# A change to a kernel

A Trainium2 kernel in raw Bass. Each change is traced through the code before it is run; then its result is given, and at the end why.

## The inputs

From the reference program:

~~~python
kernel_name = 'mk_adaln_d1_jaxref_r8_b6ec93'
~~~

The reference program's inputs, by name, type and shape:

~~~text
L0_attn_x: float32 [1, 2048, 128]
L0_attn_Wq: float32 [128, 1024]
L0_attn_bq: float32 [1024]
L0_attn_Wk: float32 [128, 256]
L0_attn_bk: float32 [256]
L0_attn_Wv: float32 [128, 256]
L0_attn_bv: float32 [256]
L0_attn_Wo: float32 [1024, 128]
L0_attn_bo: float32 [128]
L0_ffn_gate: float32 [128, 8]
L0_ffn_experts_w1: float32 [8, 128, 512]
L0_ffn_experts_w2: float32 [8, 512, 128]
L0_ffn_experts_w3: float32 [8, 128, 512]
L0_c: float32 [1, 128]
L0_wmod: float32 [128, 768]
~~~

## The kernel

This version passes the check below. Parts that the changes do not touch are left out, as marked.

~~~python
from contextlib import ExitStack
import numpy as np
import concourse.bass as bass
from concourse import mybir
ALU = mybir.AluOpType
ACT = mybir.ActivationFunctionType
AX = mybir.AxisListType
F32 = mybir.dt.float32
F32R = mybir.dt.float32r
BF16 = mybir.dt.bfloat16
P = 128
BANK = 512
HEAD = 64
HALF = HEAD // 2
LN_EPS = 1e-5
GATE_FLOOR = 0.25
MASKED = -1e30
ROPE_BASE = 10000.0
def rotary_tables(tokens):
    inv_freq = (1.0 / np.float32(ROPE_BASE) ** (np.arange(0, HEAD, 2, dtype=np.float32) / np.float32(HEAD)))
    angle = np.arange(tokens, dtype=np.float32)[:, None] * inv_freq.astype(np.float32)[None, :]
    cos, sin = np.cos(angle).astype(np.float32), np.sin(angle).astype(np.float32)
    return cos, np.concatenate([-sin, sin], 1)
def constants(tokens):
    cos, sin = rotary_tables(tokens)
    row, col = np.arange(P)[:, None], np.arange(P)[None, :]
    return {
        "k_cos": cos,
        "k_sin": sin,
        "k_ident": np.eye(P, dtype=np.float32),
        "k_causal": np.stack([np.where(col <= row, 0.0, MASKED), np.where(row <= col, 0.0, MASKED)], 1)
        .astype(np.float32),
    }
def block_kernel(nc, x_in, Wq, bq, Wk, bk, Wv, bv, Wo, bo, gate, w1, w2, w3, c, wmod,
                 cos, sin, ident_in, causal_in, out):
    T, E = x_in.shape[1], x_in.shape[2]
    GROUPS = Wk.shape[1] // HEAD
    QH = Wq.shape[1] // HEAD // GROUPS
    PAIRS = QH // 2
    TILES = T // P
    QK = (QH + 1) * HEAD
    QKV = QK + HEAD
    NX, INNER = w1.shape[0], w1.shape[2]
    IT = INNER // P
    TB = BANK // P
    SCORE_BANKS, RING_BANKS = 2, 4
    CHUNKS = TILES // TB
    SCALE = float(HEAD) ** -0.5
    assert E == P and SCALE == 0.125 and QH == 4
    PAIR_STEPS = range(CHUNKS * PAIRS)
    N_J = CHUNKS * PAIRS
    def weight(x):
        if x[0] in ("s", "max"):
            _, J, m, t, b = x if x[0] == "max" else (x[0], x[1], x[4], x[3], x[2])
            part = 1.0 if b < J % N_J // PAIRS else ((t + 1) if x[0] == "max" else (TB - t)) / TB
            return part * (3.78 if x[0] == "max" else 2.0)
        return {"pv": 2.1, "qmax": 1.5, "proj": 3.0, "low": 3.0, "qk": 3.5, "poolsum": 0.01, "maxed": 0.25,
                "diagsum": 3.3, "quadsum": 0.01, "sum": 2.8, "rowsum": 12.6, "norm": 2.8, "modulation": 0.0,
                "out": 8.0}[x[0]]
    def maxima(J, m):
        return [("max", J, m, t, b) for t in range(TB) for b in range(J % N_J // PAIRS + 1)] + [("maxed", J, m)]
    def max_steps(J):
        first, second = maxima(J, 0), maxima(J, 1)
        return first + second[:3] + [("qmax", J, 0)] + second[3:]
    def parts(ch):
        i = ch * TB
        return [("proj", i), ("proj", i + 1), ("low", i), ("proj", i + 2), ("low", i + 1), ("proj", i + 3),
                ("low", i + 2), ("low", i + 3)]
    def turned(ch):
        return [("qk", ch * TB + t) for t in range(TB)]
    def tail_steps(J):
        steps = [("sum", J, m, piece) for m in range(2) for piece in range(3)]
        steps += [("rowsum", J), ("norm", J)]
        return steps + ([("out", J // PAIRS)] if J % PAIRS == PAIRS - 1 else [])
    def diag_steps(J):
        if J // PAIRS == CHUNKS - 1:
            return [("diagsum", J, m, part) for m in range(2) for part in range(2)]
        return [("poolsum", J, m, J // PAIRS) for m in range(2)]
    main = []
    starts, pending = [], []
    for J in PAIR_STEPS:
        starts.append(len(main))
        for q in range(J // PAIRS + 1):
            for r in range(TB):
                main += [("s", J, q, r, 0), ("s", J, q, r, 1)] + pending
                if r == 0 and q > 1:
                    if q < CHUNKS - 1:
                        main += [("poolsum", J, m, q - 1) for m in range(2)]
                    else:
                        main += [("quadsum", J, m, part) for m in range(2) for part in range(4)]
                pending = [("pv", J, q, r)]
    starts.append(len(main))
    before = np.cumsum([0.0] + [weight(x) for x in main])
    begin = [float(before[k]) for k in starts]
    begin.append(begin[-1] + 30.0)
    def place(items, lo, hi):
        at = [begin[int(x)] + (x % 1) * (begin[int(x) + 1] - begin[int(x)]) for x in (lo, hi)]
        ends = np.cumsum([weight(x) for x in items])
        return [(at[0] + (at[1] - at[0]) * float(end - weight(x) / 2) / float(ends[-1]), x)
                for x, end in zip(items, ends)]
    def merge(*placed):
        return [x for _, x in sorted((y for items in placed for y in items), key=lambda y: y[0])]
    end = N_J
    side = [
# ... lines 105 to 112 left out
        place([("qmax", end, 1)], 7.71, 7.79),
        place(turned(CHUNKS + 1), 8.0, 8.36), place([("qmax", end + 1, m) for m in range(2)], 8.4, 8.7),
        place(diag_steps(5), 6.05, 6.1), place(tail_steps(5), 6.22, 6.84),
        place(diag_steps(6) + tail_steps(6), 7.0, 7.48),
        place(tail_steps(-1), 0.02, 1.1), place(diag_steps(7), 8.01, 8.38),
    ] + [place([("qmax", J, 1)], J - 0.03, J - 0.02) for J in range(2, N_J)]\
      + [place(diag_steps(J), J + 1.02, J + 1.1) for J in range(5)]\
      + [place(tail_steps(J), J + 1.36, J + 2.02) for J in range(5)]
    closing = tail_steps(-1)
    body = [("values",)] + merge([(float(b), x) for b, x in zip(before, main)], [(begin[end], x) for x in pending],
                                 *side)
    lead_in = []
    maxima_first = max_steps(end) + [("qmax", end, 1)] + max_steps(end + 1) + [("qmax", end + 1, 1)]
# ... lines 126 to 156 left out
        def emptied(self, key):
            n = self.slot_at[key]
            return self.engine_of[n], self.engine_of[:n + 1].count(self.engine_of[n])
    QUADS = 7
# ... lines 161 to 167 left out
    def acc_quad(J, m):
        J = J % N_J
        return quad_of[J, m, max(J // PAIRS - 1, 0)] % QUADS
    assert len(quad_owner) % QUADS == 0
    with ExitStack() as ctx:
        def sb(name, shape, dt=F32):
            return ctx.enter_context(nc.sbuf_tensor(name, shape, dt))
        def sem(name):
            return ctx.enter_context(nc.semaphore(name))
        PS = ctx.enter_context(nc.psum_tensor("PS", [P, 8, BANK], F32))
        SCORES, RING, AV = 0, 2, 6
        ident = sb("ident", [P, P])
        ident16 = sb("ident16", [P, P], BF16)
        causal16 = sb("causal16", [P, 2, P], BF16)
        cos_sb = sb("cos_sb", [P, TILES, HALF])
        sin_sb = sb("sin_sb", [P, TILES, HEAD])
        wqkv = sb("wqkv", [P, GROUPS + 1, QKV])
# ... lines 185 to 191 left out
        XA = sb("XA", [P, TILES, E])
# ... lines 193 to 202 left out
        q_max = sb("q_max", [P, 2, TB, QH, P], F32R)
        QT = sb("QT", [P, 2, QH, BANK], F32R)
        QMT = sb("QMT", [P, QH, BANK], F32R)
        KT = sb("KT", [P, 2, T], F32R)
        V = sb("V", [P, TILES, HEAD])
        V_next = sb("V_next", [P, 2 * TB, HEAD])
        part_max = sb("part_max", [P, TB, CHUNKS])
# ... lines 210 to 213 left out
        full = sb("full", [P, QUADS, TB, BANK])
        diag = sb("diag", [P, 2, TB, BANK])
        X = full[:, 0].rearrange("p a b -> p (a b)").rearrange("p (i e) -> p i e", e=E)
        normed = [full[:, n].rearrange("p a b -> p (a b)").rearrange("p (i e) -> p i e", e=E)
                  for n in (3, 0)]
        wmod_sb = full[:, 1].rearrange("p a b -> p (a b)")[:, 0:6 * E]
        causal = full[:, 2, 0, 0:2 * P].rearrange("p (a b) -> p a b", b=P)
        silu_c, bo_sb, gate_bo = (full[:, 2, 1, n * P:(n + 1) * P] for n in range(3))
        gate_abs, gate_sign = (full[:, 2, 2, n * 2 * E:(n + 1) * 2 * E].rearrange("p (a b) -> p a b", b=E)
                               for n in range(2))
        hidden = full[:, 1:3]
# ... lines 225 to 233 left out
            .rearrange("p (t a b) -> p t a b", a=NX, b=NX)
        logits, rank, tok_w = (full[:, 5, 3, n * TILES * NX:(n + 1) * TILES * NX]
                               .rearrange("p (t x) -> p t x", x=NX) for n in range(3))
        best = sb("best", [P, TILES])
        tok_sum = sb("tok_sum", [P, TILES])
        tok_wT = sb("tok_wT", [P, NX, TILES])
        ld_x, ld_mod, ld_const, ld_attn = (
            sem("ld_x"), sem("ld_mod"), sem("ld_const"), sem("ld_attn"))
# ... lines 242 to 245 left out
        q_scaled, masks_ready, modcol_ready = sem("q_scaled"), sem("masks_ready"), sem("modcol_ready")
        proj_added, pool_chain, rotated_ready, pool_added = (
            sem("proj_added"), sem("pool_chain"), sem("rotated_ready"), sem("pool_added"))
        ring_filled, ring_act, ring_dve, vector_chain = (
            sem("ring_filled"), sem("ring_act"), sem("ring_dve"), sem("vector_chain"))
        max_ready, scores_ready, probs_ready, pv_done = (
            sem("max_ready"), sem("scores_ready"), sem("probs_ready"), sem("pv_done"))
        diag_added, sum_ready, attn_ready = sem("diag_added"), sem("sum_ready"), sem("attn_ready")
        quad_added = sem("quad_added")
        engine_through, group_go, pads_ready, values_ready = (
            sem("engine_through"), sem("group_go"), sem("pads_ready"), sem("values_ready"))
# ... lines 257 to 265 left out
        POOL_OPS = 4
        def loop_sems(n):
            k = n.number
            return [
                (proj_added, k.get("proj", 0)), (pool_chain, POOL_OPS * k.get("proj", 0)),
                (rotated_ready, k.get("proj", 0)), (pool_added, k.get("poolsum", 0)),
                (diag_added, k.get("diagsum", 0) // 2),
                (quad_added, k.get("quadsum", 0) // TB),
                (ring_filled, len(n.engine_of)), (ring_act, n.engine_of.count("act")),
                (ring_dve, n.engine_of.count("dve")), (vector_chain, n.vector_links),
# ... lines 276 to 282 left out
        NORM_PASSES = [(0, range(CHUNKS)), (1, range(CHUNKS - 1)), (1, range(CHUNKS - 1, CHUNKS))]
        def tiles_of(chunks):
            return slice(chunks[0] * TB, (chunks[-1] + 1) * TB)
        UNITS = CHUNKS * IT
# ... lines 287 to 297 left out
            def load_expert(e, b):
                sp.dma_start(w1_sb[:, b, :], w1[bass.ds(e, 1)].rearrange("o h i -> h (o i)")).then_inc(ld_w[b], 16)
                sp.dma_start(w3_sb[:, b, :], w3[bass.ds(e, 1)].rearrange("o h i -> h (o i)")).then_inc(ld_w[b], 16)
                sp.dma_start(w2_sb[:, b, :, :], w2[bass.ds(e, 1)].rearrange("o (t p) h -> p (o t) h", p=P))\
                  .then_inc(ld_w[b], 16)
            def end_walk(n):
                for s, count in loop_sems(n):
                    if count:
                        sp.wait_ge(s, count)
                sp.wait_ge(engine_through, 4)
                for s, count in loop_sems(n):
                    if count:
                        sp.sem_clear(s)
                sp.sem_clear(engine_through)
                sp.sem_inc(group_go, 1)
# ... lines 313 to 328 left out
        def _(pool):
            chain = [0]
            def link(ins):
                chain[0] += 1
                ins.then_inc(pool_chain, 1)
                return chain[0]
# ... lines 335 to 345 left out
            nc.gpsimd.memset(attnT[:], 0.0).then_inc(pads_ready, 1)
            pool.wait_ge(ld_attn, 128)
            def walk(n, ends):
                chain[0] = 0
                for x in n.order:
                    if x[0] == "proj":
                        rotary(n, x)
                    elif x[0] == "poolsum":
                        _, J, m, q = x
                        ch = J // PAIRS
                        if q > 1:
                            pool.wait_ge(pool_added, n.at["poolsum", J, m, q - 1] + 1)
                        if q < ch:
                            pool.wait_ge(pv_done, n.at["pv", J, q, TB - 1] + 1)
                            a, b = quad_of[J, m, q] % QUADS, quad_of[J, m, q - 1] % QUADS
                            nc.gpsimd.tensor_tensor(full[:, a], full[:, a], full[:, b], ALU.add)\
                              .then_inc(pool_added, 1)
                            continue
                        pool.wait_ge(probs_ready, n.at["s", J, ch, TB - 1, m] + 1)
                        acc = full[:, acc_quad(J, m)]
                        if ch:
                            pool.wait_ge(pv_done, n.at["pv", J, ch - 1, TB - 1] + 1)
                            for r in range(TB):
                                last = nc.gpsimd.tensor_tensor(acc[:, r, r * P:BANK], acc[:, r, r * P:BANK],
# ... lines 370 to 375 left out
                pool.sem_inc(engine_through, 1)
                pool.wait_ge(group_go, ends)
            def rotary(n, x):
                i = x[1] % TILES
                pool.wait_ge(proj_added, n.at[x] + 1)
                if n.at[x] >= 2:
                    pool.wait_ge(low_ready, n.at[x] - 1)
                    pool.wait_ge(q_max_ready, n.at[x] - 1)
                qk = qkv_sb[:, i % 2, :].rearrange("p (h n) -> p h n", n=HEAD)
                rc = rot_cos[:].rearrange("p (h n) -> p h n", n=HEAD)
# ... lines 386 to 402 left out
            def gate_w2(b):
                nc.gpsimd.tensor_tensor(w2_gated[:, b], w2_sb[:, b],
                                        gates[:, 1:2, :].broadcast_to([P, IT, E]), ALU.mult).then_inc(w2_ready, 1)
            def split_w(b, e):
                for parts, w in ((w1_parts, w1_sb), (w3_parts, w3_sb)):
                    nc.gpsimd.tensor_copy(parts[:, b, 0], w[:, b]).then_inc(w_rounded, 1)
                for k, (parts, w) in enumerate(((w1_parts, w1_sb), (w3_parts, w3_sb))):
                    pool.wait_ge(w_rounded, 2 * e + 1 + k)
                    last = nc.gpsimd.tensor_tensor(parts[:, b, 1], w[:, b], parts[:, b, 0].bitcast(F32),
                                                   ALU.subtract)
                last.then_inc(w13_ready, 1)
# ... lines 414 to 433 left out
        def _(act):
# ... lines 435 to 442 left out
            def norm(n):
                k, chunks = NORM_PASSES[n]
                act.wait_ge(var_ready, n + 1)
                nc.scalar.activation(rstd[:, tiles_of(chunks)], moments[:, tiles_of(chunks), 1], ACT.Sqrt)\
                  .then_inc(std_ready, 1)
                if k == 0:
                    act.wait_ge(modcol_ready, 1)
                for r in chunks:
                    act.wait_ge(norm_transposed, k * CHUNKS + r + 1)
                    nc.scalar.activation(hT[:, r * TB:(r + 1) * TB, :].rearrange("p a b -> p (a b)"), PS[:, r, :],
                                         ACT.Identity, bias=modcol[:, 2 * k:2 * k + 1],
                                         scale=modcol[:, 2 * k + 1:2 * k + 2]).then_inc(hT_ready, 1)
                    if k == 1:
                        nc.scalar.activation(hT_hi[:, r * BANK:(r + 1) * BANK], PS[:, r, :],
                                             ACT.Identity, bias=modcol[:, 2:3], scale=modcol[:, 3:4])\
                          .then_inc(hT_rounded, 1)
            norm(0)
            def ring_to(n, dst, key, width, shape=None):
                slot = n.slot_at[key]
                act.wait_ge(ring_filled, slot + 1)
                src = PS[:, RING + slot % RING_BANKS, 0:width]
                if shape:
                    src = src.rearrange("p (a b) -> p a b", a=shape)
                nc.scalar.activation(dst, src, ACT.Copy).then_inc(ring_act, 1)
            def exps(n, x):
# ... lines 468 to 470 left out
                if q < ch:
                    k = quad_of[J, m, q]
                    if r == 0 and k in (QUADS - 2, QUADS - 1):
                        act.wait_ge(ring_filled, n.slot_at["rowsum", -1] + 1)
                    if r == 0 and k >= QUADS:
                        oJ, om, oq = quad_owner[k - QUADS]
                        if oq >= oJ // PAIRS - 1:
                            act.wait_ge(ring_filled, n.slot_at["rowsum", oJ] + 1)
                        else:
                            if ("poolsum", oJ, om, oq + 1) in n.at:
                                act.wait_ge(pool_added, n.at["poolsum", oJ, om, oq + 1] + 1)
                            else:
                                act.wait_ge(quad_added, n.at["quadsum", oJ, om, TB - 1] // TB + 1)
                    act.wait_ge(scores_ready, n.at[x] + 1)
                    nc.scalar.activation(full[:, k % QUADS, r, :], PS[:, bank, :], ACT.Exp).then_inc(probs_ready, 1)
                else:
                    if r == 0 and J > 0:
                        act.wait_ge(pv_done, n.at["pv", J - 1, (J - 1) // PAIRS, TB - 1] + 1)
                        if ("poolsum", J - 1, m, (J - 1) // PAIRS) in n.at:
                            act.wait_ge(pool_added, n.at["poolsum", J - 1, m, (J - 1) // PAIRS] + 1)
                        else:
                            act.wait_ge(diag_added, n.at["diagsum", J - 1, m, 1] // 2 + 1)
                    act.wait_ge(scores_ready, n.at[x] + 1)
                    nc.scalar.activation(diag[:, m, r, r * P:BANK], PS[:, bank, r * P:BANK], ACT.Exp)\
                      .then_inc(probs_ready, 1)
            def round_parts(n, x):
                b, ch = x[1] % TB, x[1] // TB
                act.wait_ge(rotated_ready, n.at[x] + 1)
                if ("k", x[1] - TB) in n.slot_at:
                    act.wait_ge(ring_filled, n.slot_at["k", x[1] - TB] + 1)
                q = rotated[:, b % 2, 0:QH * HEAD].rearrange("p (h n) -> p h n", n=HEAD)
                k = rotated[:, b % 2, QH * HEAD:QK].unsqueeze(1).broadcast_to([P, 2, HEAD])
                nc.scalar.copy(q_split[:, b, :, 0, :], q)
                nc.scalar.copy(k_split[:, b, 0, :].rearrange("p (a n) -> p a n", a=2), k).then_inc(parts_ready, 1)
                nc.scalar.copy(q_max[:, ch % 2, b, :, 0:HEAD], q).then_inc(q_max_ready, 1)
            def walk(n, ends):
                for x in n.order:
# ... lines 508 to 536 left out
        def _(dve):
            chain = [0]
            def link(ins):
                chain[0] += 1
                ins.then_inc(dve_chain, 1)
                dve.wait_ge(dve_chain, chain[0])
            def tile_stats(source, tiles):
                for i in tiles:
                    last = nc.vector.bn_stats(stats[:, i, :], source[:, i, :])
                link(last)
                for i in tiles:
                    last = nc.vector.bn_aggr(moments[:, i, :], stats[:, i, :])
                link(last)
            def norm_scale(n):
                t = tiles_of(NORM_PASSES[n][1])
                nc.vector.tensor_scalar(moments[:, t, 1], moments[:, t, 1], LN_EPS, None, ALU.add)\
                  .then_inc(var_ready, 1)
                dve.wait_ge(std_ready, n + 1)
                link(nc.vector.reciprocal(rstd[:, t], rstd[:, t]))
            def normalise(source, to, n):
                for r in NORM_PASSES[n][1]:
                    for i in range(r * TB, (r + 1) * TB):
                        last = nc.vector.tensor_scalar(to[:, i, :], source[:, i, :], moments[:, i, 0:1],
                                                       rstd[:, i:i + 1], ALU.subtract, ALU.mult)
                    last.then_inc(norm_ready, 1)
# ... lines 562 to 585 left out
            nc.vector.tensor_copy(modcol[:, 0:4:2], PS[:, 5, 0:4:2])
            nc.vector.tensor_scalar(modcol[:, 1:4:2], PS[:, 5, 1:4:2], 1.0, None, ALU.add).then_inc(modcol_ready, 1)
            normalise(X, normed[0], 0)
            dve.wait_ge(ld_attn, 128)
            for t in (wqkv, bqkv):
                q_cols = t[:, 0:GROUPS, 0:QH * HEAD]
                last = nc.vector.tensor_scalar(q_cols, q_cols, SCALE, None, ALU.mult)
            last.then_inc(q_scaled, 1)
            dve.wait_ge(ld_const, 80)
            nc.vector.tensor_copy(ident16[:], ident[:])
            nc.vector.tensor_copy(causal16[:], causal[:]).then_inc(masks_ready, 1)
            dve.wait_ge(q_scaled, 1)
            vlinks = [0]
            def vlink(ins):
                vlinks[0] += 1
                ins.then_inc(vector_chain, 1)
                dve.wait_ge(vector_chain, vlinks[0])
            def step(n, x, g):
                def ring_wait(key):
                    dve.wait_ge(ring_filled, n.slot_at[key] + 1)
                    return RING + n.slot_at[key] % RING_BANKS
                kind = x[0]
                if kind == "modulation":
                    modulation(x[1])
                elif kind == "proj":
                    i = x[1]
                    bank = ring_wait(x)
                    if n.at[x] >= 2:
                        dve.wait_ge(rotated_ready, n.at[x] - 1)
# ... lines 615 to 618 left out
                    nc.vector.tensor_tensor(v, PS[:, bank, QK:QKV],
                                            bqkv[:, bass.ds(g, 1), QK:QKV].rearrange("p o n -> p (o n)"), ALU.add)\
                      .then_inc(ring_dve, 1)
                elif kind == "low":
                    b = x[1] % TB
# ... lines 624 to 629 left out
                elif kind == "max":
                    _, J, m, t, b = x
                    ch = J % N_J // PAIRS
                    bank = ring_wait(x)
                    width = BANK if b < ch else (t + 1) * P
                    if ch == 0:
                        nc.vector.tensor_reduce(q_max[:, 0, t, 2 * (J % PAIRS) + m, HEAD:HEAD + 1],
                                                PS[:, bank, 0:width], AX.X, ALU.max, negate=True).then_inc(ring_dve, 1)
                    else:
                        nc.vector.reduce_max(part_max[:, t, b:b + 1], PS[:, bank, 0:width], AX.X).then_inc(ring_dve, 1)
                elif kind == "maxed":
                    _, J, m = x
                    ch = J % N_J // PAIRS
                    dve.wait_ge(ring_dve, n.emptied(("max", J, m, TB - 1, ch))[1])
                    if ch:
                        vlink(nc.vector.tensor_reduce(q_max[:, ch % 2, :, 2 * (J % PAIRS) + m, HEAD],
                                                      part_max[:, :, 0:ch + 1], AX.X, ALU.max, negate=True))
                    dve.sem_inc(max_ready, 1)
                elif kind == "quadsum":
                    _, J, m, k = x
                    q = CHUNKS - 2
                    if k == 0:
                        dve.wait_ge(pv_done, n.at["pv", J, q, TB - 1] + 1)
                        dve.wait_ge(pool_added, n.at["poolsum", J, m, q - 1] + 1)
                    a, b = quad_of[J, m, q] % QUADS, quad_of[J, m, q - 1] % QUADS
                    last = nc.vector.tensor_tensor(full[:, a, k], full[:, a, k], full[:, b, k], ALU.add)
                    if k == TB - 1:
                        last.then_inc(quad_added, 1)
                elif kind == "diagsum":
                    _, J, m, part = x
                    ch = J // PAIRS
                    acc = full[:, acc_quad(J, m)]
                    if part == 0:
                        dve.wait_ge(probs_ready, n.at["s", J, ch, TB - 1, m] + 1)
                        dve.wait_ge(quad_added, n.at["quadsum", J, m, TB - 1] // TB + 1)
                    for r in ((0, 3), (1, 2))[part]:
                        last = nc.vector.tensor_tensor(acc[:, r, r * P:BANK], acc[:, r, r * P:BANK],
                                                       diag[:, m, r, r * P:BANK], ALU.add)
                    if part == 1:
                        last.then_inc(diag_added, 1)
                elif kind == "sum":
                    _, J, m, piece = x
                    ch = J // PAIRS
                    acc = full[:, acc_quad(J, m)]
                    if piece == 0 and J >= 0:
                        if ("poolsum", J, m, ch) in n.at:
                            dve.wait_ge(pool_added, n.at["poolsum", J, m, ch] + 1)
                        else:
                            dve.wait_ge(diag_added, n.at["diagsum", J, m, 1] // 2 + 1)
                    if ch == 0:
                        if piece == 2:
# ... lines 681 to 688 left out
                elif kind == "rowsum":
                    J = x[1]
# ... lines 691 to 696 left out
                elif kind == "norm":
                    J = x[1]
# ... lines 699 to 709 left out
            def walk(n, g, ends):
                vlinks[0] = 0
                for x in n.order:
                    step(n, x, g + 1 if x[0] == "proj" and x[1] >= TILES else g)
                dve.sem_inc(engine_through, 1)
                dve.wait_ge(group_go, ends)
# ... lines 716 to 751 left out
            def gate_up(e0, u):
                dve.wait_ge(silu_ready, e0 * UNITS + u + 1)
                ch, it = divmod(u, IT)
                nc.vector.tensor_tensor(hidden[:, ch % 2, it, :], silu_g[:, u % 2, :], PS[:, 2 * (u % 2) + 1, :],
                                        ALU.mult).then_inc(hidden_ready, 1)
            def add_expert(e0, ch):
                dve.wait_ge(y_filled, e0 * CHUNKS + ch + 1)
                e = e0 + ch // CHUNKS
                for t in range(TB):
                    i = ch % CHUNKS * TB + t
                    nc.vector.scalar_tensor_tensor(
                        out=XA[:, i, :], in0=PS[:, 4 + ch % 2, t * P:(t + 1) * P],
                        scalar=tok_wT[:, bass.ds(e, 1), i:i + 1].rearrange("p o t -> p (o t)"), in1=XA[:, i, :],
                        op0=ALU.mult, op1=ALU.add).then_inc(y_added, 1)
            def turn_of(e0, last_turn):
                for ch in range(2 * CHUNKS):
                    for it in range(2 if ch == 0 else 0, IT):
                        gate_up(e0, ch * IT + it)
                    if ch >= 1:
                        add_expert(e0, ch - 1)
                if not last_turn:
                    gate_up(e0 + 2, 0)
                    gate_up(e0 + 2, 1)
                add_expert(e0, 2 * CHUNKS - 1)
# ... lines 776 to 781 left out
        def _(pe):
# ... lines 783 to 792 left out
            def norm(n):
                k, chunks = NORM_PASSES[n]
                if k == 0:
                    pe.wait_ge(ld_const, 80)
                for r in chunks:
                    pe.wait_ge(norm_ready, k * CHUNKS + r + 1)
                    for t in range(TB):
                        last = nc.tensor.transpose(PS[:, r, t * P:(t + 1) * P], normed[k][:, r * TB + t, :], ident[:])
                    last.then_inc(norm_transposed, 1)
            norm(0)
            pe.wait_ge(hT_ready, CHUNKS)
            pe.wait_ge(masks_ready, 1)
            known = {}
            def need(s, value):
                if known.get(id(s), 0) < value:
                    known[id(s)] = value
                    pe.wait_ge(s, value)
            def step(n, x, g):
                def ring_bank(key):
                    k = n.slot_at[key]
                    if k >= RING_BANKS:
                        engine = n.engine_of[k - RING_BANKS]
                        need(ring_sem[engine], n.engine_of[:k - RING_BANKS + 1].count(engine))
                    return RING + k % RING_BANKS
                def taken(key):
                    if key in n.slot_at:
                        engine, count = n.emptied(key)
                        need(ring_sem[engine], count)
# ... lines 821 to 825 left out
                elif kind == "qk":
# ... lines 827 to 829 left out
                    for h in range(QH):
                        last = nc.tensor.transpose(PS[:, bank, h * P:(h + 1) * P],
                                                   q_split[:, i % TB, h].rearrange("p a b -> p (a b)").bitcast(F32),
                                                   ident[:])
                    last.then_inc(ring_filled, 1)
                    bank = ring_bank(("k", i))
                    for m in range(2):
                        last = nc.tensor.transpose(PS[:, bank, m * P:(m + 1) * P], k_split[:, i % TB, m].bitcast(F32),
                                                   ident[:])
                    last.then_inc(ring_filled, 1)
                elif kind == "max":
                    _, J, m, t, b = x
                    taken(("k", J // PAIRS * TB + t))
                    ch, h = J % N_J // PAIRS, 2 * (J % PAIRS) + m
                    bank = ring_bank(x)
                    last_bank = b == ch
                    w = (t + 1) * P if last_bank else BANK
                    last = nc.tensor.matmul(PS[:, bank, 0:w], QT[:, ch % 2, h, t * P:(t + 1) * P],
                                            KT[:, 0, b * BANK:b * BANK + w], start=True, stop=not last_bank)
                    if last_bank:
                        last = nc.tensor.matmul(PS[:, bank, w - P:w], ident16[:], causal16[:, 0, :],
                                                start=False, stop=True)
                    last.then_inc(ring_filled, 1)
                elif kind == "qmax":
                    _, J, m = x
                    need(max_ready, n.at["maxed", J, m] + 1)
# ... lines 856 to 858 left out
                    for t in range(TB):
                        last = nc.tensor.transpose(PS[:, bank, t * P:(t + 1) * P],
                                                   q_max[:, J // PAIRS % 2, t, 2 * (J % PAIRS) + m, :].bitcast(F32),
                                                   ident[:])
                    last.then_inc(ring_filled, 1)
                elif kind == "s":
                    _, J, q, r, m = x
# ... lines 866 to 873 left out
                    o = PS[:, bank, q0:BANK]
                    nc.tensor.matmul(o, KT[:, 0, kt * P:(kt + 1) * P], QT[:, ch % 2, h, q0:BANK],
                                     start=True, stop=False)
                    last = nc.tensor.matmul(o, KT[:, 1, kt * P:(kt + 1) * P], QMT[:, h, q0:BANK],
                                            start=False, stop=q < ch)
                    if q == ch:
                        last = nc.tensor.matmul(PS[:, bank, q0:q0 + P], ident16[:], causal16[:, 1, :],
                                                start=False, stop=True)
                    last.then_inc(scores_ready, 1)
                elif kind == "pv":
                    _, J, q, r = x
                    ch = J // PAIRS
                    need(probs_ready, n.at["s", J, q, r, 1] + 1)
                    need(values_ready, 1)
                    if q == 0 and r == 0 and J >= 1:
                        need(attn_ready, n.at["norm", J - 2] + 1)
                    kt = q * TB + r
                    q0 = r * P if q == ch else 0
                    for m in range(2):
                        pT = full[:, quad_of[J, m, q] % QUADS, r, :] if q < ch else diag[:, m, r, q0:BANK]
                        last = nc.tensor.matmul(PS[HEAD * m:HEAD * (m + 1), AV + J % 2, q0:BANK], V[:, kt, :],
                                                pT, start=(kt == 0), stop=(kt == ch * TB + TB - 1))
                    last.then_inc(pv_done, 1)
                elif kind == "rowsum":
                    J = x[1]
# ... lines 899 to 918 left out
            def walk(n, g, ends):
                known.clear()
                for x in n.order:
                    step(n, x, g + 1 if x[0] == "proj" and x[1] >= TILES else g)
                pe.sem_inc(engine_through, 1)
                pe.wait_ge(group_go, ends)
# ... lines 925 to 939 left out
            def gate_up(e0, u, first=False):
                b, it, ch = u // UNITS, u % IT, u % UNITS // IT
                if u % UNITS == 0:
                    pe.wait_ge(w13_ready, e0 + b + 1)
                if not first:
                    pe.wait_ge(hidden_ready, e0 * UNITS + u - 1)
                for m, w in enumerate((w1_parts, w3_parts)):
                    for k, (part, h) in enumerate(((0, hT_hi), (0, hT_lo), (1, hT_hi))):
                        last = nc.tensor.matmul(PS[:, 2 * (u % 2) + m, :], w[:, b, part, it * P:(it + 1) * P],
                                                h[:, ch * BANK:(ch + 1) * BANK], start=(k == 0), stop=(k == 2))
                last.then_inc(gu_filled, 1)
# ... lines 951 to 966 left out
            def turn_of(e0, last_turn):
                for ch in range(2 * CHUNKS):
                    for it in range(2 if ch == 0 else 0, IT):
                        gate_up(e0, ch * IT + it)
                        if ch >= 1 and it in after:
                            down(e0, ch - 1, after[it])
                if not last_turn:
                    gate_up(e0 + 2, 0)
                    gate_up(e0 + 2, 1)
                down(e0, 2 * CHUNKS - 1, range(TB))
# ... lines 977 to 981 left out
_INS = ["L0_attn_x", "L0_attn_Wq", "L0_attn_bq", "L0_attn_Wk", "L0_attn_bk", "L0_attn_Wv", "L0_attn_bv",
        "L0_attn_Wo", "L0_attn_bo", "L0_ffn_gate", "L0_ffn_experts_w1", "L0_ffn_experts_w2",
        "L0_ffn_experts_w3", "L0_c", "L0_wmod"]
_OUTS = [((1, 2048, 128), "float32")]
def kernel(**inputs):
# ... lines 987 to 994 left out
    for name, a in laid.items():
        arrays[f"in_{name}_dram"] = a
        args.append(nc.dram_tensor(f"in_{name}_dram", a.shape, _mybir.dt.from_np(a.dtype), kind="ExternalInput").ap())
    for i, (shape, dtype) in enumerate(_OUTS):
        dt = _mybir.dt.from_np(_np.dtype(dtype))
        args.append(nc.dram_tensor(f"out_{i}_dram", shape, dt, kind="ExternalOutput").ap())
# ... lines 1001 to 1004 left out
~~~

## The check

Each version is built for the chip and then run in the instruction-level simulator with its race detector on. The run must end, and the outputs must be finite and agree with the reference within bounds. A version can fail by a data race, a semaphore race, a deadlock, NaN or inf, wrong values, a read of memory that it has not written, or a refusal by the build. The simulator fills memory that was never written with NaN and refuses most reads of bytes that still belong to an earlier tile.

## Change 1, to the kernel above

~~~diff
--- before.py
+++ after.py
@@ -28,8 +28,8 @@
         "k_cos": cos,
         "k_sin": sin,
         "k_ident": np.eye(P, dtype=np.float32),
-        "k_causal": np.stack([np.where(col <= row, 0.0, MASKED), np.where(row <= col, 0.0, MASKED)], 1)
-        .astype(np.float32),
+        "k_causal": np.concatenate([np.zeros((P, BANK - P)), np.where(col <= row, 0.0, MASKED),
+                                    np.where(row <= col, 1.0, 0.0)], 1).astype(np.float32),
     }
 def block_kernel(nc, x_in, Wq, bq, Wk, bk, Wv, bv, Wo, bo, gate, w1, w2, w3, c, wmod,
                  cos, sin, ident_in, causal_in, out):
@@ -54,7 +54,7 @@
             _, J, m, t, b = x if x[0] == "max" else (x[0], x[1], x[4], x[3], x[2])
             part = 1.0 if b < J % N_J // PAIRS else ((t + 1) if x[0] == "max" else (TB - t)) / TB
             return part * (3.78 if x[0] == "max" else 2.0)
-        return {"pv": 2.1, "qmax": 1.5, "proj": 3.0, "low": 3.0, "qk": 3.5, "poolsum": 0.01, "maxed": 0.25,
+        return {"tri": 0.0, "pv": 2.1, "qmax": 1.5, "proj": 3.0, "low": 3.0, "qk": 3.5, "poolsum": 0.01, "maxed": 0.25,
                 "diagsum": 3.3, "quadsum": 0.01, "sum": 2.8, "rowsum": 12.6, "norm": 2.8, "modulation": 0.0,
                 "out": 8.0}[x[0]]
     def maxima(J, m):
@@ -78,17 +78,26 @@
         return [("poolsum", J, m, J // PAIRS) for m in range(2)]
     main = []
     starts, pending = [], []
+    starts_at = np.cumsum([0] + [TB * (J // PAIRS + 1) for J in PAIR_STEPS])
     for J in PAIR_STEPS:
         starts.append(len(main))
         for q in range(J // PAIRS + 1):
             for r in range(TB):
-                main += [("s", J, q, r, 0), ("s", J, q, r, 1)] + pending
+                step_of = TB * q + r + starts_at[J]
+                main += [("s", J, q, r, 0), ("s", J, q, r, 1)]
+                main += [x for due, x in pending if due <= step_of]
+                pending = [(due, x) for due, x in pending if due > step_of]
                 if r == 0 and q > 1:
                     if q < CHUNKS - 1:
                         main += [("poolsum", J, m, q - 1) for m in range(2)]
                     else:
                         main += [("quadsum", J, m, part) for m in range(2) for part in range(4)]
-                pending = [("pv", J, q, r)]
+                if q == J // PAIRS:
+                    soon = J == 0 and r == TB - 1
+                    main += [("tri", J, r)] * soon
+                    pending += [(step_of + 1, ("tri", J, r))] * (not soon) + [(step_of + 2, ("pv", J, q, r))]
+                else:
+                    pending.append((step_of + 1, ("pv", J, q, r)))
     starts.append(len(main))
     before = np.cumsum([0.0] + [weight(x) for x in main])
     begin = [float(before[k]) for k in starts]
@@ -113,13 +122,13 @@
         place([("qmax", end, 1)], 7.71, 7.79),
         place(turned(CHUNKS + 1), 8.0, 8.36), place([("qmax", end + 1, m) for m in range(2)], 8.4, 8.7),
         place(diag_steps(5), 6.05, 6.1), place(tail_steps(5), 6.22, 6.84),
-        place(diag_steps(6) + tail_steps(6), 7.0, 7.48),
+        place(diag_steps(6) + tail_steps(6), 7.07, 7.5),
         place(tail_steps(-1), 0.02, 1.1), place(diag_steps(7), 8.01, 8.38),
     ] + [place([("qmax", J, 1)], J - 0.03, J - 0.02) for J in range(2, N_J)]\
       + [place(diag_steps(J), J + 1.02, J + 1.1) for J in range(5)]\
       + [place(tail_steps(J), J + 1.36, J + 2.02) for J in range(5)]
     closing = tail_steps(-1)
-    body = [("values",)] + merge([(float(b), x) for b, x in zip(before, main)], [(begin[end], x) for x in pending],
+    body = [("values",)] + merge([(float(b), x) for b, x in zip(before, main)], [(begin[end], x) for _, x in pending],
                                  *side)
     lead_in = []
     maxima_first = max_steps(end) + [("qmax", end, 1)] + max_steps(end + 1) + [("qmax", end + 1, 1)]
@@ -177,8 +186,8 @@
         PS = ctx.enter_context(nc.psum_tensor("PS", [P, 8, BANK], F32))
         SCORES, RING, AV = 0, 2, 6
         ident = sb("ident", [P, P])
-        ident16 = sb("ident16", [P, P], BF16)
-        causal16 = sb("causal16", [P, 2, P], BF16)
+        causal_max = sb("causal_max", [P, BANK], BF16)
+        causal_keep = sb("causal_keep", [P, 1, P], BF16)
         cos_sb = sb("cos_sb", [P, TILES, HALF])
         sin_sb = sb("sin_sb", [P, TILES, HEAD])
         wqkv = sb("wqkv", [P, GROUPS + 1, QKV])
@@ -217,8 +226,8 @@
         normed = [full[:, n].rearrange("p a b -> p (a b)").rearrange("p (i e) -> p i e", e=E)
                   for n in (3, 0)]
         wmod_sb = full[:, 1].rearrange("p a b -> p (a b)")[:, 0:6 * E]
-        causal = full[:, 2, 0, 0:2 * P].rearrange("p (a b) -> p a b", b=P)
-        silu_c, bo_sb, gate_bo = (full[:, 2, 1, n * P:(n + 1) * P] for n in range(3))
+        causal = full[:, 2, 0:2].rearrange("p a b -> p (a b)")[:, 0:BANK + P]
+        silu_c, bo_sb, gate_bo = (full[:, 2, 1, n * P:(n + 1) * P] for n in range(1, 4))
         gate_abs, gate_sign = (full[:, 2, 2, n * 2 * E:(n + 1) * 2 * E].rearrange("p (a b) -> p a b", b=E)
                                for n in range(2))
         hidden = full[:, 1:3]
@@ -234,8 +243,7 @@
             .rearrange("p (t a b) -> p t a b", a=NX, b=NX)
         logits, rank, tok_w = (full[:, 5, 3, n * TILES * NX:(n + 1) * TILES * NX]
                                .rearrange("p (t x) -> p t x", x=NX) for n in range(3))
-        best = sb("best", [P, TILES])
-        tok_sum = sb("tok_sum", [P, TILES])
+        best, tok_sum = (full[:, 5, 3, 3 * TILES * NX + n * TILES:3 * TILES * NX + (n + 1) * TILES] for n in range(2))
         tok_wT = sb("tok_wT", [P, NX, TILES])
         ld_x, ld_mod, ld_const, ld_attn = (
             sem("ld_x"), sem("ld_mod"), sem("ld_const"), sem("ld_attn"))
@@ -250,6 +258,7 @@
             sem("ring_filled"), sem("ring_act"), sem("ring_dve"), sem("vector_chain"))
         max_ready, scores_ready, probs_ready, pv_done = (
             sem("max_ready"), sem("scores_ready"), sem("probs_ready"), sem("pv_done"))
+        diag_masked = sem("diag_masked")
         diag_added, sum_ready, attn_ready = sem("diag_added"), sem("sum_ready"), sem("attn_ready")
         quad_added = sem("quad_added")
         engine_through, group_go, pads_ready, values_ready = (
@@ -269,7 +278,7 @@
             return [
                 (proj_added, k.get("proj", 0)), (pool_chain, POOL_OPS * k.get("proj", 0)),
                 (rotated_ready, k.get("proj", 0)), (pool_added, k.get("poolsum", 0)),
-                (diag_added, k.get("diagsum", 0) // 2),
+                (diag_masked, k.get("tri", 0)), (diag_added, k.get("diagsum", 0) // 2),
                 (quad_added, k.get("quadsum", 0) // TB),
                 (ring_filled, len(n.engine_of)), (ring_act, n.engine_of.count("act")),
                 (ring_dve, n.engine_of.count("dve")), (vector_chain, n.vector_links),
@@ -361,7 +370,7 @@
                             nc.gpsimd.tensor_tensor(full[:, a], full[:, a], full[:, b], ALU.add)\
                               .then_inc(pool_added, 1)
                             continue
-                        pool.wait_ge(probs_ready, n.at["s", J, ch, TB - 1, m] + 1)
+                        pool.wait_ge(diag_masked, n.at["tri", J, TB - 1] + 1)
                         acc = full[:, acc_quad(J, m)]
                         if ch:
                             pool.wait_ge(pv_done, n.at["pv", J, ch - 1, TB - 1] + 1)
@@ -484,8 +493,9 @@
                     act.wait_ge(scores_ready, n.at[x] + 1)
                     nc.scalar.activation(full[:, k % QUADS, r, :], PS[:, bank, :], ACT.Exp).then_inc(probs_ready, 1)
                 else:
+                    if J > 0:
+                        act.wait_ge(pv_done, n.at["pv", J - 1, (J - 1) // PAIRS, r] + 1)
                     if r == 0 and J > 0:
-                        act.wait_ge(pv_done, n.at["pv", J - 1, (J - 1) // PAIRS, TB - 1] + 1)
                         if ("poolsum", J - 1, m, (J - 1) // PAIRS) in n.at:
                             act.wait_ge(pool_added, n.at["poolsum", J - 1, m, (J - 1) // PAIRS] + 1)
                         else:
@@ -592,9 +602,10 @@
                 last = nc.vector.tensor_scalar(q_cols, q_cols, SCALE, None, ALU.mult)
             last.then_inc(q_scaled, 1)
             dve.wait_ge(ld_const, 80)
-            nc.vector.tensor_copy(ident16[:], ident[:])
-            nc.vector.tensor_copy(causal16[:], causal[:]).then_inc(masks_ready, 1)
+            nc.vector.tensor_copy(causal_keep[:, 0, :], causal[:, BANK:BANK + P])
+            nc.vector.tensor_copy(causal_max[:], causal[:, 0:BANK]).then_inc(masks_ready, 1)
             dve.wait_ge(q_scaled, 1)
+            dve.wait_ge(masks_ready, 1)
             vlinks = [0]
             def vlink(ins):
                 vlinks[0] += 1
@@ -632,9 +643,16 @@
                     ch = J % N_J // PAIRS
                     bank = ring_wait(x)
                     width = BANK if b < ch else (t + 1) * P
+                    scores = PS[:, bank, 0:width]
                     if ch == 0:
-                        nc.vector.tensor_reduce(q_max[:, 0, t, 2 * (J % PAIRS) + m, HEAD:HEAD + 1],
-                                                PS[:, bank, 0:width], AX.X, ALU.max, negate=True).then_inc(ring_dve, 1)
+                        nc.vector.tensor_tensor_reduce(out=scores, in0=scores, in1=causal_max[:, BANK - width:BANK],
+                                                       scale=-1.0, scalar=-MASKED, op0=ALU.add, op1=ALU.min,
+                                                       accum_out=q_max[:, 0, t, 2 * (J % PAIRS) + m, HEAD:HEAD + 1])\
+                          .then_inc(ring_dve, 1)
+                    elif b == ch:
+                        nc.vector.tensor_tensor_reduce(out=scores, in0=scores, in1=causal_max[:, BANK - width:BANK],
+                                                       scale=1.0, scalar=MASKED, op0=ALU.add, op1=ALU.max,
+                                                       accum_out=part_max[:, t, b:b + 1]).then_inc(ring_dve, 1)
                     else:
                         nc.vector.reduce_max(part_max[:, t, b:b + 1], PS[:, bank, 0:width], AX.X).then_inc(ring_dve, 1)
                 elif kind == "maxed":
@@ -645,6 +663,13 @@
                         vlink(nc.vector.tensor_reduce(q_max[:, ch % 2, :, 2 * (J % PAIRS) + m, HEAD],
                                                       part_max[:, :, 0:ch + 1], AX.X, ALU.max, negate=True))
                     dve.sem_inc(max_ready, 1)
+                elif kind == "tri":
+                    _, J, r = x
+                    dve.wait_ge(probs_ready, n.at["s", J, J // PAIRS, r, 1] + 1)
+                    corner = diag[:, :, r, r * P:(r + 1) * P]
+                    nc.vector.scalar_tensor_tensor(out=corner, in0=corner, scalar=-MASKED,
+                                                   in1=causal_keep[:].broadcast_to([P, 2, P]),
+                                                   op0=ALU.min, op1=ALU.mult).then_inc(diag_masked, 1)
                 elif kind == "quadsum":
                     _, J, m, k = x
                     q = CHUNKS - 2
@@ -660,7 +685,7 @@
                     ch = J // PAIRS
                     acc = full[:, acc_quad(J, m)]
                     if part == 0:
-                        dve.wait_ge(probs_ready, n.at["s", J, ch, TB - 1, m] + 1)
+                        dve.wait_ge(diag_masked, n.at["tri", J, TB - 1] + 1)
                         dve.wait_ge(quad_added, n.at["quadsum", J, m, TB - 1] // TB + 1)
                     for r in ((0, 3), (1, 2))[part]:
                         last = nc.vector.tensor_tensor(acc[:, r, r * P:BANK], acc[:, r, r * P:BANK],
@@ -801,7 +826,6 @@
                     last.then_inc(norm_transposed, 1)
             norm(0)
             pe.wait_ge(hT_ready, CHUNKS)
-            pe.wait_ge(masks_ready, 1)
             known = {}
             def need(s, value):
                 if known.get(id(s), 0) < value:
@@ -842,14 +866,9 @@
                     taken(("k", J // PAIRS * TB + t))
                     ch, h = J % N_J // PAIRS, 2 * (J % PAIRS) + m
                     bank = ring_bank(x)
-                    last_bank = b == ch
-                    w = (t + 1) * P if last_bank else BANK
-                    last = nc.tensor.matmul(PS[:, bank, 0:w], QT[:, ch % 2, h, t * P:(t + 1) * P],
-                                            KT[:, 0, b * BANK:b * BANK + w], start=True, stop=not last_bank)
-                    if last_bank:
-                        last = nc.tensor.matmul(PS[:, bank, w - P:w], ident16[:], causal16[:, 0, :],
-                                                start=False, stop=True)
-                    last.then_inc(ring_filled, 1)
+                    w = (t + 1) * P if b == ch else BANK
+                    nc.tensor.matmul(PS[:, bank, 0:w], QT[:, ch % 2, h, t * P:(t + 1) * P],
+                                     KT[:, 0, b * BANK:b * BANK + w], start=True, stop=True).then_inc(ring_filled, 1)
                 elif kind == "qmax":
                     _, J, m = x
                     need(max_ready, n.at["maxed", J, m] + 1)
@@ -874,16 +893,15 @@
                     o = PS[:, bank, q0:BANK]
                     nc.tensor.matmul(o, KT[:, 0, kt * P:(kt + 1) * P], QT[:, ch % 2, h, q0:BANK],
                                      start=True, stop=False)
-                    last = nc.tensor.matmul(o, KT[:, 1, kt * P:(kt + 1) * P], QMT[:, h, q0:BANK],
-                                            start=False, stop=q < ch)
-                    if q == ch:
-                        last = nc.tensor.matmul(PS[:, bank, q0:q0 + P], ident16[:], causal16[:, 1, :],
-                                                start=False, stop=True)
-                    last.then_inc(scores_ready, 1)
+                    nc.tensor.matmul(o, KT[:, 1, kt * P:(kt + 1) * P], QMT[:, h, q0:BANK],
+                                     start=False, stop=True).then_inc(scores_ready, 1)
                 elif kind == "pv":
                     _, J, q, r = x
                     ch = J // PAIRS
-                    need(probs_ready, n.at["s", J, q, r, 1] + 1)
+                    if q == ch:
+                        need(diag_masked, n.at["tri", J, r] + 1)
+                    else:
+                        need(probs_ready, n.at["s", J, q, r, 1] + 1)
                     need(values_ready, 1)
                     if q == 0 and r == 0 and J >= 1:
                         need(attn_ready, n.at["norm", J - 2] + 1)
~~~

### Trace

1. The diff, in order.
 - `k_causal`: from [128,2,128] to [128,640]. It holds 384 zero columns, the additive triangle, then the 1/0 keep triangle.
 - `weight`, `main`, `pending`: new item `tri`, later `pv`, and `starts_at`. The tail of J=6 moves to 7.07.
 - `ident16` and `causal16` go. `causal_max` [128,512] BF16 and `causal_keep` [128,1,128] BF16 come.
 - `causal`, `silu_c`, `bo_sb`, `gate_bo` move inside `full[:, 2]`. `best` and `tok_sum` move into `full[:, 5, 3]`.
 - New semaphore `diag_masked`, also in `loop_sems`. Pool `poolsum`, DVE `diagsum` and PE `pv` on the diagonal now wait on it.
 - ACT diagonal exps wait for the previous pair's `pv` per r.
 - DVE setup copies change and a self wait on `masks_ready` is added. `max` uses `tensor_tensor_reduce`. `tri` is new on DVE.
 - PE: `pe.wait_ge(masks_ready, 1)` is removed, and the mask matmuls go.

2. Overlays in `full`. `causal` is 640 columns of the flat 1024: `full[:,2,0,0:512]` and `full[:,2,1,0:128]`. The three small tensors take n=1..3, columns 128..511 of row 1, so nothing is shared. `best` starts after 3*TILES*NX. With TILES=16 the end is 48*NX+32, which fits 512 for NX up to 10. Its uses are in left-out lines. SBUF growth per partition is 1024+256-256-512-64-64 = 384 bytes; the full total cannot be formed here.

3. Mask for the maxima. For t=0, width is 128 and `causal_max[:, 384:512]` is exactly the triangle. For t=3, width is 512 and in1 is 384 zeros plus the triangle. Rows are queries and columns are keys, so `col <= row` is right. At ch=0 the value is -(s+mask), reduced by min from 1e30, which gives -max. At b == ch it is a max from -1e30. This assumes `scale` multiplies the op0 result; the builder's definition is not printed. Only in0 is in PSUM and in1 is in SBUF, so the Trainium skill's PSUM page (at most one PSUM tensor input for a VectorE instruction) is kept. The output to PSUM is fp32. `ring_dve` is raised by the same instruction, so PE reuses the bank only afterwards.

4. Can the unmasked exp upset `tri`? The corner is `diag[:, :, r, r*P:(r+1)*P]`, [128,2,128], and in1 broadcasts to the same shape. `min` with 1e30 bounds a large finite value before the multiply by 0, giving 0. Keys are partitions and queries are columns, so `row <= col` is the right keep mask. Values are finite when summed.

5. Order around `diag`. DVE `tri` waits `probs_ready` for s(J, ch, r, 1). ACT is a strict FIFO, so m=0 is covered. PE `pv` on the diagonal waits `diag_masked` for that r, which carries the exp as well. Pool and DVE sums wait for tri r=3. The next pair's exp at r waits `pv_done` of J-1 at r, and at r == 0 also for the sum of J-1, per m. So each rewrite follows `tri`, `pv` and the sum. This chain holds.

6. Does the later `pv` close a cycle? `starts_at` is 0, 4, 8, 16, ...
 - J=0: tri 0, 1, 2 come at steps 1, 2, 3, and tri 3 is immediate at step 3. `pv` 0..3 come at steps 2, 3, 4, 5.
 - J=1: exp(1,0,0) needs `pv` 0 (step 2) and poolsum(0), whose `tri` is at step 3. Exp at r=2 needs `pv` 2, at step 4. s(1,0,3) on PE is at step 7 and needs that exp. s(2,0,0) needs exp(1,0,3), which needs `pv` 3 at step 5. All of these are issued earlier.
 - Middle, J=6: tri(6,3) is emitted after s(7,0,0,*) and pv(6,3,2), about 6.1 units past begin[7]. J=7 is about 92 units long, so 7.07 is 6.4 units, and the first diagsum lands near 7.9. On DVE `tri` precedes the diagsum that waits for it.
 - Last: pending is pv(7,3,2), tri(7,3), pv(7,3,3) at 8.0, and diagsum(7) starts after 8.01.
No cycle appears in the printed placements; lines 105 to 112 are left out.

7. `diag_masked` is raised by DVE only, once per tri. Its count is in `loop_sems`, so `end_walk` waits for it and clears it after `engine_through` reaches 4. The next walk starts after `group_go`. No semaphore race follows.

8. What else did the removed PE wait carry? The DVE order is: `normalise(X, normed[0], 0)`; `dve.wait_ge(ld_attn, 128)`; scaling of `wqkv` and `bqkv`, with `last.then_inc(q_scaled, 1)`; the mask copies, with `masks_ready`. Before the change, `pe.wait_ge(masks_ready, 1)` put all PE work after the in-place write of `q_cols` in `wqkv`. It also put PE after the DMA that `ld_attn` counts. The mask operands are gone from PE, but the projection weights are not.

9. Does `pe.wait_ge(hT_ready, CHUNKS)` replace it? `hT_ready` comes from ACT `norm(0)`, which waits `var_ready`, `modcol_ready` and `norm_transposed`. The last comes from PE after `norm_ready`, raised inside `normalise`. Every one of these DVE increments stands before the scaling. So `hT_ready` = 4 can be reached while DVE is still waiting for `ld_attn` or scaling `wqkv`.

10. Does another printed wait cover it? Before the first `proj`, PE shows only `ld_const`, `norm_ready` and `hT_ready`, and none of these follows the scaling. `ring_bank` waits nothing for slots 0 to 3. `dve.wait_ge(q_scaled, 1)` and the added `dve.wait_ge(masks_ready, 1)` hold DVE only. DVE's own `proj` item comes after the PE matmul it waits for, so it orders nothing before the read. The `proj` body of PE `step` and PE's opening lines are left out; a wait on `q_scaled` there would close this, but none is printed. Bank 5, read for `modcol`, stays ordered through `modcol_ready` and ACT.

11. The scaling and the first projection touch the same `wqkv` bytes on two engines. The architecture page of the Trainium skill says that the engines run in parallel and synchronise only through semaphores. On the printed lines the DVE write and the PE read are unordered. That is a missing edge on every schedule, met at the first `proj`. Wrong scores would be the secondary effect. The mask arithmetic, the `diag` hand-offs and the schedule close. The forecast is a data race on `wqkv`, with doubt left for the unseen PE lines.

Verdict before the run: it fails with a data race (chance of passing: 36 in 100).

### Result

The version passed the check. It also gave the right result on a Trainium2 chip.

## Why change 1 passed

A near version deadlocked:

~~~text
DeadlockException: Deadlock detected!
simulate(): machine quiescent with 44 timeline(s) still parked — deadlock:
  core 0 I-1168: parked on SemWait { wait: SyncWait { sync_type: semaphore, id: 125, ant_name: Some("scores_ready"), wait_mode: sem_ge_imm, wait_value: Some(133), wait_reg: None }, receive_overhead_ns: 8 }
  core 0 I-2282: parked on SemWait { wait: SyncWait { sync_type: semaphore, id: 128, ant_name: Some("diag_masked"), wait_mode: sem_ge_imm, wait_value: Some(28), wait_reg: None }, receive_overhead_ns: 11 }
[cut]
~~~

From that version to this one:

~~~diff
--- before.py
+++ after.py
@@ -123,5 +123,5 @@
         place(turned(CHUNKS + 1), 8.0, 8.36), place([("qmax", end + 1, m) for m in range(2)], 8.4, 8.7),
         place(diag_steps(5), 6.05, 6.1), place(tail_steps(5), 6.22, 6.84),
-        place(diag_steps(6) + tail_steps(6), 7.0, 7.48),
+        place(diag_steps(6) + tail_steps(6), 7.07, 7.5),
         place(tail_steps(-1), 0.02, 1.1), place(diag_steps(7), 8.01, 8.38),
     ] + [place([("qmax", J, 1)], J - 0.03, J - 0.02) for J in range(2, N_J)]\
~~~

The place closest to breaking is DVE's own order at the start of J=7. `diagsum` now waits `dve.wait_ge(diag_masked, n.at["tri", J, TB - 1] + 1)`, and only `tri`, also on DVE, raises that semaphore. An in-order engine that meets the wait before its own increment never leaves it. The Trainium skill's PSUM page states that the VectorE queue is strict FIFO; the wait and the increment are in the code.

tri(6,3) is emitted after s(7,0,0,0), s(7,0,0,1) and pv(6,3,2), at 2.0+2.0+2.1 = 6.1 units past `begin[7]`. J=7 is about 91.7 units long. With `7.0, 7.48` the first diagsum of J=6 lands at about 1.6, before the tri. With `7.07, 7.5` it lands at about 6.4+1.4 = 7.8, after it.

The message fits. J=0 to 6 hold 28 tris, so `diag_masked` 28 is tri(6,3). Both DVE's diagsum and PE's pv(6,3,3) wait for that value; the message does not say which one I-2282 is. J=0 to 6 also hold 128 `s` items, so `scores_ready` 133 is s(7,0,2,0), the next `s` item that PE issues after pv(6,3,3). Likely PE stopped there and ACT starved. The other J use `poolsum` on Pool for the diagonal, except J=7, whose diagsum is placed from 8.01, after its last tri at 8.0.

The trace in hindsight. Step 11 went wrong, in what it drew from steps 8 to 10. Step 9 is right that `hT_ready` does not order the scaling, and step 10 is right about the printed lines. Step 8 overstates with "all PE work": the transposes of PE's `norm(0)` stand before the removed wait. The removed `pe.wait_ge(masks_ready, 1)` was taken as the only edge from the in-place scaling of `wqkv` to PE's first projection, and step 11 called it "a missing edge on every schedule". The race detector reported nothing, so that claim is false for the simulated program; which line orders the pair is not printed.

The printed code gave reason for caution. The scaling has its own semaphore, `last.then_inc(q_scaled, 1)`, apart from `masks_ready`, whose named operands `ident16` and `causal16` PE no longer reads. Step 10 itself recorded that the `proj` body and PE's opening lines were not visible, so "none is printed" could support a question, not a certain fault.

Step 6 did the work that decides the case: 6.1 against a first diagsum near 7.9 (7.8 to 7.9 on recount), with tri ahead on DVE. It did not say that the moved start 7.07 was what secured this, nor try 7.0. The other closed steps stand.

To carry over. When a wait is moved to a semaphore that the same in-order engine raises, place the increment and the wait on that engine's list with the schedule's own weights, at each pair boundary. When a removed wait seems to guard other data too, look for that data's own semaphore before calling the edge lost.
